# Layer-norm of the attention input rebuilt around a host-transposed copy of x with row statistics broadcast through DRAM

A Trainium2 kernel in raw Bass, reviewed for correctness before it was run.

## The reference

~~~python
import numpy as np
import jax
import jax.numpy as jnp
def _softmax(x, axis=-1):
    return jax.nn.softmax(x, axis=axis)
def _gelu(x):
    return jax.nn.gelu(x, approximate=True)
def _silu(x):
    return jax.nn.silu(x)
def _sigmoid(x):
    return jax.nn.sigmoid(x)
def _layernorm(x, axis=-1, eps=1e-05):
    m = jnp.mean(x, axis=axis, keepdims=True)
    v = jnp.var(x, axis=axis, keepdims=True)
    return (x - m) / jnp.sqrt(v + eps)
def _scatter_add(tgt, idx, src, axis=0):
    return tgt.at[idx].add(src)
def _segment_sum(src, seg, n):
    return jax.ops.segment_sum(src, seg, n)
kernel_name = 'mk_sandwich_d1_jaxref_r8_bfec11'
def setup_inputs(seed: int=0):
    np.random.seed(seed)
    _w = jnp.asarray
    def _L0_attn_setup():
        import jax, jax.numpy as jnp
        import numpy as np
        H = 8
        D = 64
        E = 128
        def sinusoidal_pe(T, d, dtype=jnp.float32):
            pos = jnp.arange(T, dtype=jnp.float32)[:, None]
            div = jnp.exp(jnp.arange(0, d, 2, dtype=jnp.float32) * (-np.log(10000.0) / d))
            ang = pos * div
            pe = jnp.stack([jnp.sin(ang), jnp.cos(ang)], axis=-1).reshape(T, d)
            return pe.astype(dtype)
        key = jax.random.key(seed)
        k1, k2, k3 = jax.random.split(key, 3)
        B, T = (2, 256)
        x = jax.random.normal(k1, (B, T, E), dtype=jnp.float32)
        Wqkv = jax.random.normal(k2, (3 * H * D, E), dtype=jnp.float32) * (1.0 / np.sqrt(E))
        Wo = jax.random.normal(k3, (E, H * D), dtype=jnp.float32) * (1.0 / np.sqrt(H * D))
        return {'x': x, 'Wqkv': Wqkv, 'Wo': Wo}
    _L0_attn_in = _L0_attn_setup()
    def _L0_ffn_setup():
        import jax, jax.numpy as jnp
        import numpy as np
        D_MODEL = 128
        key = jax.random.key(seed)
        k_x, k_w, k_a1, k_a2 = jax.random.split(key, 4)
        x = jax.random.normal(k_x, (4, 256, D_MODEL), dtype=jnp.float32)
        weight = jax.random.normal(k_w, (D_MODEL, D_MODEL), dtype=jnp.float32) * 0.02
        aux_weight1 = jax.random.normal(k_a1, (D_MODEL, D_MODEL), dtype=jnp.float32) * 0.02
        aux_weight2 = jax.random.normal(k_a2, (D_MODEL, D_MODEL), dtype=jnp.float32) * 0.02
        bias = jnp.zeros((D_MODEL,), dtype=jnp.float32)
        return {'x': x, 'weight': weight, 'aux_weight1': aux_weight1, 'aux_weight2': aux_weight2, 'bias': bias}
    _L0_ffn_in = _L0_ffn_setup()
    _d = {'L0_attn_x': _L0_attn_in['x'], 'L0_attn_Wqkv': _L0_attn_in['Wqkv'], 'L0_attn_Wo': _L0_attn_in['Wo'], 'L0_ffn_weight': _L0_ffn_in['weight'], 'L0_ffn_aux_weight1': _L0_ffn_in['aux_weight1'], 'L0_ffn_aux_weight2': _L0_ffn_in['aux_weight2'], 'L0_ffn_bias': _L0_ffn_in['bias']}
    _x0 = _d['L0_attn_x']
    _d['L0_attn_x'] = jax.random.normal(jax.random.fold_in(jax.random.key(seed), 1), (32, 256, 128), dtype=_x0.dtype)
    del _x0
    return _d
def reference(L0_attn_x, L0_attn_Wqkv, L0_attn_Wo, L0_ffn_weight, L0_ffn_aux_weight1, L0_ffn_aux_weight2, L0_ffn_bias):
    def _L0_attn_ref(x, Wqkv, Wo):
        import jax, jax.numpy as jnp
        import numpy as np
        H = 8
        D = 64
        E = 128
        def sinusoidal_pe(T, d, dtype=jnp.float32):
            pos = jnp.arange(T, dtype=jnp.float32)[:, None]
            div = jnp.exp(jnp.arange(0, d, 2, dtype=jnp.float32) * (-np.log(10000.0) / d))
            ang = pos * div
            pe = jnp.stack([jnp.sin(ang), jnp.cos(ang)], axis=-1).reshape(T, d)
            return pe.astype(dtype)
        B, T, _ = x.shape
        qkv = jnp.einsum('bte,fe->btf', x, Wqkv)
        qkv = qkv.reshape(B, T, H, 3 * D)
        q, k, v = jnp.split(qkv, 3, axis=-1)
        q = q.transpose(0, 2, 1, 3)
        k = k.transpose(0, 2, 1, 3)
        v = v.transpose(0, 2, 1, 3)
        pe = sinusoidal_pe(T, D, q.dtype)
        q = q + pe[None, None]
        k = k + pe[None, None]
        causal = jnp.tril(jnp.ones((T, T), dtype=bool))
        scores = jnp.einsum('bhtd,bhsd->bhts', q, k) / jnp.sqrt(jnp.asarray(D, q.dtype))
        scores = jnp.where(causal[None, None], scores, jnp.asarray(-jnp.inf, q.dtype))
        probs = jax.nn.softmax(scores, axis=-1)
        attn = jnp.einsum('bhts,bhsd->bhtd', probs, v)
        out = attn.transpose(0, 2, 1, 3).reshape(B, T, H * D)
        out = jnp.einsum('btf,ef->bte', out, Wo)
        return out
    def _L0_ffn_ref(x, weight, aux_weight1, aux_weight2, bias):
        import jax, jax.numpy as jnp
        import numpy as np
        D_MODEL = 128
        h = jnp.einsum('btc,cd->btd', x, weight)
        h = jnp.einsum('btc,cd->btd', h, aux_weight1)
        h = jnp.einsum('btc,cd->btd', h, aux_weight2)
        return jnp.tanh(h + bias)
    x = L0_attn_x
    x = x + _layernorm(_L0_attn_ref(_layernorm(x, axis=-1), L0_attn_Wqkv, L0_attn_Wo), axis=-1)
    x = x + _layernorm(_L0_ffn_ref(_layernorm(x, axis=-1), L0_ffn_weight, L0_ffn_aux_weight1, L0_ffn_aux_weight2, L0_ffn_bias), axis=-1)
    return x
_drawn_inputs = setup_inputs
def setup_inputs(seed=0):
    import zlib
    import numpy as np
    out = dict(_drawn_inputs(seed))
    spreads = {'L0_ffn_bias': (0.0, 0.1)}
    factors = {}
    for name, (base, spread) in spreads.items():
        noise = np.random.default_rng([zlib.crc32(name.encode()), seed]).standard_normal(out[name].shape)
        drawn = base * np.exp(spread * noise) if base else spread * noise
        out[name] = jnp.asarray(drawn.astype(out[name].dtype))
    for name, factor in factors.items():
        out[name] = (out[name] * factor).astype(out[name].dtype)
    return out
~~~

## The kernel before

This version passed the check below.

Parts that the change does not touch are left out, as marked.

~~~python
from contextlib import ExitStack
import numpy as np
import concourse.bass as bass
from concourse import mybir
ALU = mybir.AluOpType
ACT = mybir.ActivationFunctionType
AX_X = mybir.AxisListType.X
F32 = mybir.dt.float32
F32R = mybir.dt.float32r
BF16 = mybir.dt.bfloat16
P = 128
EPS = 1e-5
MASKED = -3.0e38
HIGHEST = 3.0e38
class Batch:
    def __init__(self, half, parity, total):
        self.half, self.parity, self.total = half, parity, total
    def plus(self, n):
        q, parity = divmod(self.parity + n, 2)
        return Batch(self.half + q, parity, self.total)
    def times(self, k, add=0):
        return self.half * (2 * k) + (k * self.parity + add)
    def is_first(self):
        return isinstance(self.half, int) and 2 * self.half + self.parity == 0
    def is_below(self, n):
        return isinstance(self.half, int) and 2 * self.half + self.parity < n
    def exists(self):
        return not isinstance(self.half, int) or 0 <= 2 * self.half + self.parity < self.total
def wait(eng, sem, value):
    if not isinstance(value, int) or value > 0:
        eng.wait_ge(sem, value)
def constants(T, D):
    pos = np.arange(T, dtype=np.float32)[:, None]
    div = np.exp(np.arange(0, D, 2, dtype=np.float32) * np.float32(-np.log(10000.0) / D))
    ang = (pos * div.astype(np.float32)).astype(np.float32)
    pe = np.stack([np.sin(ang), np.cos(ang)], axis=-1).reshape(T, D).astype(np.float32)
    pe_t = np.concatenate([pe.T, pe.T], axis=0)
    scale = np.float32(D ** -0.5)
    pe_qk = np.concatenate([pe_t * scale, pe_t], axis=1)
    causal = np.where(np.arange(P)[None, :] <= np.arange(P)[:, None], 0.0, MASKED).astype(np.float32)
    mask = np.concatenate([np.zeros((P, P), np.float32), causal], axis=1)
    return np.ascontiguousarray(pe_qk), np.ascontiguousarray(mask), np.eye(P, dtype=np.float32)
def build_block(nc, x, w_qkv_t, w_o_t, w1_t, w2, w3, bias, out, H):
    B, T, E = x.shape
    D = w_o_t.shape[0] // H
    TT = T // P
    PAIRS = H // 2
    F = H * D
    SCALE = float(D) ** -0.5
    assert E == P and TT == 2 and 2 * D == P and PAIRS == 4 and B % 2 == 0 and B >= 10
    SC = T + P
    pe_np, mask_np, ident_np = constants(T, D)
# ... lines 53 to 57 left out
    with ExitStack() as ctx:
        def sb(name, shape, dt=F32):
            return ctx.enter_context(nc.sbuf_tensor(name, shape, dt))
        def ps(name, shape):
            return ctx.enter_context(nc.psum_tensor(name, shape, F32))
        def sem(name):
            return ctx.enter_context(nc.semaphore(name))
# ... lines 65 to 81 left out
        warm = sb("warm", [P, 512], BF16)
        half_power, eps, touched = (sb(n, [P, TT]) for n in ("half_power", "eps", "touched"))
        def two(name, shape, dt=F32):
            return [sb(f"{name}{i}", shape, dt) for i in range(2)]
        def two_dram(name):
            return [nc.dram_tensor(f"{name}{i}", [P, TT, E], F32, kind="Internal").ap() for i in range(2)]
        x_in, x_res = two("x_in", [P, TT, E]), two("x_res", [P, TT, E])
        xn = two("xn", [P, TT, E])
        xt_hi, xt_lo = two("xt_hi", [P, T], F32R), two("xt_lo", [P, T], F32R)
        x_blocks, x_rows, xt = two("x_blocks", [P, TT, E]), two_dram("x_rows"), two("xt", [P, TT, E])
        y_blocks, y_rows = two("y_blocks", [P, TT, E]), two_dram("y_rows")
        vals = two("vals", [P, TT, F])
        heads_t = two("heads_t", [P, PAIRS, T])
        attn, attn_n = two("attn", [P, TT, E]), two("attn_n", [P, TT, E])
        x1, yn = two("x1", [P, TT, E]), two("yn", [P, TT, E])
        yt = two("yt", [P, T])
        ffn_th, ffn_n, x2 = (two(n, [P, TT, E]) for n in ("ffn_th", "ffn_n", "x2"))
        qk = two("qk", [P, 2 * T])
        pt0, pt1 = two("pt0", [P, 2, T]), two("pt1", [P, 2, P])
# ... lines 101 to 107 left out
        warm_set = sem("warm_set")
        qk_made, qk_kept = sem("qk_made"), sem("qk_kept")
        scores_made, scores_seen, max_found, exps_done, inv_found = sem("scores_made"), sem("scores_seen"), sem("max_found"), sem("exps_done"), sem("inv_found")
        scaled, scaled_first = sem("scaled"), [sem(f"scaled_first{k}") for k in range(2)]
        turned, pt0_kept, pt1_kept = sem("turned"), sem("pt0_kept"), sem("pt1_kept")
        turn_begun = sem("turn_begun")
        heads_made, heads_kept = sem("heads_made"), [sem(f"heads_kept{k}") for k in range(2)]
        vals_made, vals_kept = sem("vals_made"), sem("vals_kept")
        x_turned, x_hi_kept, x_lo_kept = sem("x_turned"), sem("x_hi_kept"), sem("x_lo_kept")
        x_blocked, x_sent, x_moved = sem("x_blocked"), [sem(f"x_sent{i}") for i in range(2)], [sem(f"x_moved{i}") for i in range(2)]
        y_blocked, y_sent, y_moved = sem("y_blocked"), [sem(f"y_sent{i}") for i in range(2)], [sem(f"y_moved{i}") for i in range(2)]
        attn_made, attn_kept, x1_made, out_made = sem("attn_made"), sem("attn_kept"), sem("x1_made"), sem("out_made")
        y_turned, y_kept, ffn_made, tanh_done = (sem(n) for n in ("y_turned", "y_kept", "ffn_made", "tanh_done"))
        norms = {}
        for n in ("x", "attn", "y", "ffn"):
            norms[n] = dict(
                stats=sb(f"{n}_stats", [P, TT, 6]), moments=sb(f"{n}_moments", [P, TT, 2]),
                var_eps=sb(f"{n}_var_eps", [P, TT]), rstd=sb(f"{n}_rstd", [P, TT]), stats_taken=sem(f"{n}_stats_taken"),
                centered=sem(f"{n}_centered"), moments_taken=sem(f"{n}_moments_taken"),
# ... lines 127 to 131 left out
        def later(b, k, n):
            q, k = divmod(k + n, 2)
            return b.plus(q), k
        def moves(b, origin):
            return b.half + (1 if b.parity >= origin else 0)
        def wait_moved(eng, b, moved, origin):
            wait(eng, moved[b.parity], moves(b, origin) * 16)
        def turned_x(b):
            return xt[b.parity][:, :, :].rearrange("p t e -> p (t e)")
# ... lines 141 to 152 left out
        def _(sp):
            def rows(dram, b):
                n = b.times(1)
                view = dram[:, n, :, :] if isinstance(n, int) else dram[:, bass.ds(n, 1), :, :]
                return view if isinstance(n, int) else view.rearrange("p a t e -> p (a t) e")
            def load(b, dst, loaded):
                sp.dma_start(dst[b.parity][:, :, :], rows(x_dram, b)).then_inc(loaded[b.parity], 16)
            def load_x(b):
                if not b.exists() or b.is_below(2):
                    return
                wait(sp, norms["x"]["normed"], b.times(1, -1))
                load(b, x_in, x_loaded)
            def load_res(b):
                if not b.exists():
                    return
                wait(sp, x1_made, b.times(1, -1))
                load(b, x_res, res_loaded)
            def send(b, blocks, to, sent):
                for j in range(P // 32):
                    r = slice(32 * j, 32 * (j + 1))
                    place = to[b.parity][:, :, r].rearrange("(i p) t c -> p t i c", p=32)
                    sp.dma_start(place, blocks[b.parity][r, :, :].rearrange("p t (i c) -> p t i c", c=32)).then_inc(sent[b.parity], 16)
            def send_x(b):
                if not b.exists() or b.is_below(2):
                    return
                sp.wait_ge(x_blocked, b.times(1, -1))
                send(b, x_blocks, x_rows, x_sent)
            def read_x(b):
                if not b.exists() or b.is_below(2):
                    return
                sp.wait_ge(x_sent[b.parity], moves(b, 2) * 64)
                sp.dma_start(xt[b.parity][:, :, :], x_rows[b.parity]).then_inc(x_moved[b.parity], 16)
            def send_y(b):
                if not b.exists() or not b.plus(1).exists():
                    return
                sp.wait_ge(y_blocked, b.times(1, 1))
                send(b, y_blocks, y_rows, y_sent)
            def read_y(b):
                if not b.exists() or not b.plus(1).exists():
                    return
                sp.wait_ge(y_sent[b.parity], moves(b, 0) * 64)
                sp.dma_start(yt[b.parity][:, :], y_rows[b.parity].rearrange("p t e -> p (t e)")).then_inc(y_moved[b.parity], 16)
            def store(b):
                if not b.exists():
                    return
                sp.wait_ge(out_made, b.times(1, 1))
                sp.dma_start(rows(out_dram, b), x2[b.parity][:, :, :]).then_inc(stored[b.parity], 16)
            def slot(b, k):
                if k == 0:
                    load_x(b.plus(3))
                    read_y(b.plus(-3))
                    load_res(b.plus(-1))
                    send_x(b.plus(2))
                    send_y(b.plus(-2))
                    read_x(b.plus(2))
                else:
                    store(b.plus(-3))
            load(first, x_in, x_loaded)
            for i in range(2):
                part = slice(i * F, (i + 1) * F)
                sp.dma_start(w_raw[:, part], w_qkv_t[:, part]).then_inc(w_in[i], 16)
            sp.dma_start(pe[:, :], pe_dram).then_inc(pe_in, 16)
            load(first.plus(1), x_in, x_loaded)
            sp.wait_ge(zeros_set, 5)
            for i in range(3):
                sp.dma_start(bias_raw[32 * i:32 * i + 1, :], bias.rearrange("(a n) -> a n", a=1)).then_inc(bias_in, 16)
            sp.dma_start(w1t_sb[:, :], w1_t).then_inc(ffn_in, 16)
            sp.dma_start(w2_sb[:, :], w2).then_inc(ffn_in, 16)
            sp.dma_start(w3_sb[:, :], w3).then_inc(ffn_in, 16)
            for b in range(-3, 4):
                for k in range(2):
# ... lines 224 to 227 left out
            for b in range(B - 4, B + 4):
                for k in range(2):
                    slot(Batch(b // 2, b % 2, B), k)
            sp.wait_ge(stored[0], 16 * (B // 2))
            sp.wait_ge(stored[1], 16 * (B // 2))
        @block.scalar
        def _(act):
            act.wait_ge(zeros_set, 2)
            nc.scalar.activation(touched[:, :], eps[:, :], ACT.Exp)
            act.dma_start(ident[:, :], ident_dram).then_inc(ident_in, 16)
            act.dma_start(w_raw[:, 2 * F:3 * F], w_qkv_t[:, 2 * F:3 * F]).then_inc(w_in[2], 16)
            act.dma_start(mask[:, :], mask_dram).then_inc(mask_in, 16)
            act.dma_start(wo[:, :, :], w_o_t.rearrange("(c f) e -> f c e", f=P)).then_inc(wo_in, 16)
            def round_w(i):
                part = slice(i * F, (i + 1) * F)
# ... lines 243 to 255 left out
            def scale_probs(b):
                if not b.exists():
                    return
                act.wait_ge(inv_found, pairs(b, 0, 1))
                for t, (lo, hi) in enumerate(((0, T), (T, SC))):
                    for h in range(2):
# ... lines 262 to 264 left out
            def keep_vals(b, t):
                if not b.exists():
                    return
                act.wait_ge(vals_made, b.times(2, t + 1))
                wait(act, heads_made, units(b, -2))
                nc.scalar.copy(vals[b.parity][:, t, :], misc_bank[:, :]).then_inc(vals_kept, 1)
            def keep_turned(b, k, j):
                if not b.exists():
                    return
                wait(act, heads_made, units(b, k))
                act.wait_ge(turned, pairs(b, k, j + 1))
                nc.scalar.copy(pt0[j][:, :, :].rearrange("p h (n f c) -> p (h n) f c", n=2, f=2),
                               turned_banks[:, :, 0:T].rearrange("p f (n c) -> p n f c", c=D)).then_inc(pt0_kept, 1)
                nc.scalar.copy(pt1[j][:, :, :].rearrange("p h (f c) -> p h f c", f=2),
                               turned_banks[:, :, T:T + P].rearrange("p f (n c) -> p n f c", c=D)).then_inc(pt1_kept, 1)
            def keep_x_hi(b):
                if not b.exists():
                    return
                if b.is_below(2):
                    act.wait_ge(x_turned, b.times(1, 1))
                else:
                    wait_moved(act, b, x_moved, 2)
                wait(act, qk_made, pairs(b, -2, 0))
                wait(act, vals_made, b.times(2, -2))
                nc.scalar.copy(xt_hi[b.parity][:, :], misc_bank[:, 0:T] if b.is_below(2) else turned_x(b)
                               ).then_inc(x_hi_kept, 1)
            def keep_y_last():
                act.wait_ge(y_turned, 1)
                act.wait_ge(ffn_made, B - 2)
                nc.scalar.copy(yt[1][:, :], misc_bank[:, T:2 * T]).then_inc(y_kept, 1)
            def tanh(b):
                if not b.exists():
                    return
                act.wait_ge(ffn_made, b.times(1, 1))
                wait(act, norms["ffn"]["normed"], b.times(1, -1))
                nc.scalar.activation(ffn_th[b.parity][:, :, :], misc_bank[:, T:2 * T].rearrange("p (t e) -> p t e", t=TT),
                                     ACT.Tanh).then_inc(tanh_done, 1)
            def keep_attn(b):
                if not b.exists():
                    return
                act.wait_ge(attn_made, b.times(1, 1))
                wait(act, norms["attn"]["normed"], b.times(1, -1))
                nc.scalar.copy(attn[b.parity][:, :, :], misc_bank[:, 0:T].rearrange("p (t e) -> p t e", t=TT)
                               ).then_inc(attn_kept, 1)
            def slot(b, k):
                if k == 0:
                    keep_vals(b.plus(-1), 0)
                    exps(b.plus(-1), 1, 1)
                    keep_turned(b.plus(-1), 0, 0)
                    keep_vals(b.plus(-1), 1)
                    keep_turned(b.plus(-1), 0, 1)
                    exps(b, 0, 0)
                    keep_attn(b.plus(-2))
                    exps(b, 0, 1)
                    keep_turned(b.plus(-1), 1, 0)
                    keep_x_hi(b.plus(1))
                    scale_probs(b)
                else:
                    tanh(b.plus(-3))
                    keep_turned(b.plus(-1), 1, 1)
                    exps(b, 1, 0)
            def begin():
                round_w(0)
                keep_x_hi(first)
                round_w(1)
# ... lines 330 to 388 left out
        def _(pool):
            nc.gpsimd.memset(half_power[:, :], -0.5).then_inc(zeros_set, 1)
            nc.gpsimd.memset(eps[:, :], EPS).then_inc(zeros_set, 1)
            nc.gpsimd.memset(warm[:, :], 0.0).then_inc(warm_set, 1)
            nc.gpsimd.memset(bias_raw[:, :], 0.0).then_inc(zeros_set, 1)
            nc.gpsimd.memset(bias_parts[:, :], 0.0).then_inc(zeros_set, 1)
            nc.gpsimd.memset(part_ones[:, :], 0.0).then_inc(zeros_set, 1)
            def make_rstd(name, b):
                n = norms[name]
                pool.wait_ge(n["moments_taken"], b.times(1, 1))
                wait(pool, n["normed"], b.times(1))
                nc.gpsimd.tensor_tensor(n["var_eps"][:, :], n["moments"][:, :, 1], eps[:, :], ALU.add
                                        ).then_inc(n["eps_added"], 1)
                pool.wait_ge(n["eps_added"], b.times(1, 1))
                nc.gpsimd.tensor_tensor(n["rstd"][:, :], n["var_eps"][:, :], half_power[:, :], ALU.pow
                                        ).then_inc(n["rstd_made"], 1)
            def normalise(name, b, source, to):
                n = norms[name]
                mean = n["moments"][:, :, 0:1].to_broadcast([P, TT, E])
                pool.wait_ge(n["rstd_made"], b.times(1, 1))
                nc.gpsimd.tensor_tensor(to[:, :, :], source[:, :, :], mean, ALU.subtract).then_inc(n["centered"], 1)
                pool.wait_ge(n["centered"], b.times(1, 1))
                nc.gpsimd.tensor_tensor(to[:, :, :], to[:, :, :], n["rstd"][:, :].unsqueeze(2).to_broadcast([P, TT, E]),
                                        ALU.mult).then_inc(n["normed"], 1)
            def scale_probs(b, k):
                if not b.exists():
                    return
                pool.wait_ge(inv_found, pairs(b, k, 2))
                for t, (lo, hi) in enumerate(((0, T), (T, SC))):
                    some = probs[k][1][:, :, lo:hi]
                    inv = inv_sum[k][1][:, 2 * t:2 * t + 2].unsqueeze(2).to_broadcast([P, 2, hi - lo])
                    ins = nc.gpsimd.tensor_tensor(some, some, inv, ALU.mult)
                ins.then_inc(scaled, 1)
            def norm_x(b):
                if not b.exists():
                    return
                make_rstd("x", b)
                if b.is_first():
                    return
                if b.is_below(4):
                    wait(pool, x_turned, b.times(1, -1))
                else:
                    pool.wait_ge(x_blocked, b.times(1, -3))
                normalise("x", b, x_in[b.parity], xn[b.parity])
            def rstd_y(b):
                make_rstd("y", b)
            def norm_y(b):
                if not b.exists():
                    return
                make_rstd("y", b)
                wait(pool, y_blocked, b.times(1, -1))
                normalise("y", b, x1[b.parity], yn[b.parity])
            def rstd_ffn(b):
                make_rstd("ffn", b)
            def norm_ffn(b):
                if not b.exists():
                    return
                make_rstd("ffn", b)
                wait(pool, out_made, b.times(1, -1))
                normalise("ffn", b, ffn_th[b.parity], ffn_n[b.parity])
            def make_out(b):
                if not b.exists():
                    return
                pool.wait_ge(norms["ffn"]["normed"], b.times(1, 1))
                pool.wait_ge(x1_made, b.times(1, 1))
                wait(pool, stored[b.parity], b.half * 16)
                nc.gpsimd.tensor_tensor(x2[b.parity][:, :, :], ffn_n[b.parity][:, :, :],
                                        x1[b.parity][:, :, :], ALU.add).then_inc(out_made, 1)
# ... lines 457 to 460 left out
            def make_x1(b):
                if not b.exists():
                    return
                pool.wait_ge(norms["attn"]["normed"], b.times(1, 1))
                pool.wait_ge(res_loaded[b.parity], (b.half + 1) * 16)
                wait(pool, out_made, b.times(1, -1))
                wait(pool, norms["y"]["normed"], b.times(1, -1))
                nc.gpsimd.tensor_tensor(x1[b.parity][:, :, :], attn_n[b.parity][:, :, :],
                                        x_res[b.parity][:, :, :], ALU.add).then_inc(x1_made, 1)
            def slot(b, k):
                if k == 0:
                    rstd_attn(b.plus(-2))
                    make_x1(b.plus(-2))
                    norm_x(b.plus(2))
                    norm_y(b.plus(-2))
                else:
                    scale_probs(b, 0)
                    norm_ffn(b.plus(-3))
                    make_out(b.plus(-3))
                    scale_probs(b, 1)
            def split_bias():
                pool.wait_ge(zeros_set, 5)
                for i in range(3):
                    q = slice(32 * i, 32 * i + 1)
                    nc.gpsimd.memset(part_ones[q, :], 1.0).then_inc(zeros_set, 1)
                    pool.wait_ge(zeros_set, 6 + i)
                pool.wait_ge(bias_in, 16 * 3)
                nc.gpsimd.tensor_copy(bias_hi[:, :], bias_raw[:, :]).then_inc(bias_split, 1)
                pool.wait_ge(bias_split, 1)
                nc.gpsimd.tensor_tensor(bias_rest[:, :], bias_raw[:, :], bias_hi[:, :], ALU.subtract).then_inc(bias_split, 1)
                pool.wait_ge(bias_split, 2)
                nc.gpsimd.tensor_copy(bias_mid[:, :], bias_rest[:, :]).then_inc(bias_split, 1)
                pool.wait_ge(bias_split, 3)
                nc.gpsimd.tensor_tensor(bias_raw[:, :], bias_rest[:, :], bias_mid[:, :], ALU.subtract).then_inc(bias_split, 1)
                pool.wait_ge(bias_split, 4)
                for i, part in enumerate((bias_hi, bias_mid, bias_raw)):
                    q = slice(32 * i, 32 * i + 1)
                    nc.gpsimd.tensor_copy(bias_parts[q, :].rearrange("p (t e) -> p t e", t=TT),
                                          part[q, :].unsqueeze(1).to_broadcast([1, TT, E])).then_inc(bias_ready, 1)
                    pool.wait_ge(bias_ready, i + 1)
            def begin():
                pool.wait_ge(zeros_set, 5)
                norm_x(first)
                norm_x(first.plus(1))
                split_bias()
                norm_x(first.plus(2))
                scale_probs(first, 0)
                scale_probs(first, 1)
                norm_x(first.plus(3))
                scale_probs(first.plus(1), 0)
                scale_probs(first.plus(1), 1)
                rstd_attn(first)
                scale_probs(first.plus(2), 0)
                make_x1(first)
                norm_x(first.plus(4))
                norm_y(first)
                scale_probs(first.plus(2), 1)
            def end():
                rstd_attn(last.plus(-2))
                make_x1(last.plus(-2))
                norm_y(last.plus(-2))
                scale_probs(last, 0)
                norm_ffn(last.plus(-3))
                make_out(last.plus(-3))
                rstd_attn(last.plus(-1))
                make_x1(last.plus(-1))
# ... lines 527 to 536 left out
        def _(dve):
# ... lines 538 to 542 left out
                                                         ALU.mult, ALU.subtract)
                else:
                    ins = nc.vector.tensor_tensor(w_lo[:, part], w_raw[:, part], w_hi[:, part].bitcast(F32), ALU.subtract)
                ins.then_inc(w_lo_made, 1)
            def keep_fused(n):
                dve.wait_ge(fused_pe, n + 1)
                nc.vector.tensor_copy((w12t_sb, wf)[n][:, :], heads_bank[:, n * P:(n + 1) * P]).then_inc(fused_dve, 1)
            def take_stats(name, b, source):
                n = norms[name]
                wait(dve, n["normed"], b.times(1))
                for t in range(TT):
                    ins = nc.vector.bn_stats(n["stats"][:, t, :], source[:, t, :])
                ins.then_inc(n["stats_taken"], 1)
            def wait_stats(name, b):
                if b.exists():
                    dve.wait_ge(norms[name]["stats_taken"], b.times(1, 1))
            def take_moments(name, b):
                if not b.exists():
                    return
# ... lines 562 to 610 left out
            def keep_qk(b, k, j):
# ... lines 612 to 616 left out
                wait(dve, scores_made, pairs(b, k, j - 1))
                nc.vector.tensor_tensor(qk[j][:, :], qk_bank[:, :], pe[:, :], ALU.add).then_inc(qk_kept, 1)
            def invert_sums(b, k, j):
                if not b.exists():
                    return
                dve.wait_ge(exps_done, pairs(b, k, j + 1))
                nc.vector.reciprocal(inv_sum[k][j][:, :], row_sum[k][j][:, :]).then_inc(inv_found, 1)
            def scale_probs(b):
                if not b.exists():
# ... lines 626 to 638 left out
                                      ).then_inc(heads_kept[k], 1)
            def keep_x_lo(b):
                if not b.exists():
                    return
                dve.wait_ge(x_hi_kept, b.times(1, 1))
                wait(dve, qk_made, pairs(b, -2, 0))
                wait(dve, vals_made, b.times(2, -2))
                nc.vector.tensor_tensor(xt_lo[b.parity][:, :], misc_bank[:, 0:T] if b.is_below(2) else turned_x(b),
                                        xt_hi[b.parity][:, :].bitcast(F32), ALU.subtract).then_inc(x_lo_kept, 1)
            def turn_x_blocks(b):
                if not b.exists() or b.is_below(2):
                    return
                dve.wait_ge(norms["x"]["normed"], b.times(1, 1))
                if not b.is_below(4):
                    wait_moved(dve, b.plus(-2), x_moved, 2)
                nc.vector.transpose(x_blocks[b.parity][:, :, :], xn[b.parity][:, :, :]).then_inc(x_blocked, 1)
            def turn_y_blocks(b):
                if not b.exists() or not b.plus(1).exists():
                    return
                dve.wait_ge(norms["y"]["normed"], b.times(1, 1))
                if not b.is_below(2):
                    wait_moved(dve, b.plus(-2), y_moved, 0)
                nc.vector.transpose(y_blocks[b.parity][:, :, :], yn[b.parity][:, :, :]).then_inc(y_blocked, 1)
            def slot(b, k):
                if k == 0:
# ... lines 664 to 677 left out
                else:
# ... lines 679 to 684 left out
                    invert_sums(b, 0, 1)
                    take_moments("y", b.plus(-2))
                    stats_ffn(b.plus(-3))
                    keep_qk(b.plus(1), 0, 0)
                    row_max(b, 1, 1)
                    wait_stats("ffn", b.plus(-3))
                    invert_sums(b, 1, 0)
                    take_moments("ffn", b.plus(-3))
                    keep_heads(b.plus(-1), 1)
                    turn_x_blocks(b.plus(2))
                    keep_qk(b.plus(1), 0, 1)
            def norm_first():
                n = norms["x"]
                dve.wait_ge(n["rstd_made"], 1)
                for t in range(TT):
                    nc.vector.tensor_scalar(xn[0][:, t, :], x_in[0][:, t, :], n["moments"][:, t, 0:1], n["rstd"][:, t:t + 1],
                                            ALU.subtract, ALU.mult).then_inc(n[("centered", "normed")[t]], 1)
            def scale_last():
                dve.wait_ge(scaled, units(last, 1))
# ... lines 704 to 708 left out
                ins.then_inc(scaled, 1)
            def norm_last(name, source, to):
                n = norms[name]
                dve.wait_ge(n["rstd_made"], B)
                for t in range(TT):
                    ins = nc.vector.scalar_tensor_tensor(to[:, t, :], source[:, t, :], n["moments"][:, t, 0:1],
                                                         n["rstd"][:, t:t + 1].to_broadcast([P, E]), ALU.subtract, ALU.mult)
                ins.then_inc(n["normed"], 1)
            def stats_attn_last():
                dve.wait_ge(attn_made, B)
                take_stats("attn", last, qk_bank[:, 0:T].rearrange("p (t e) -> p t e", t=TT))
            def norm_attn_last():
                dve.wait_ge(x1_made, B - 2)
                n = norms["attn"]
                dve.wait_ge(n["rstd_made"], B)
                for t in range(TT):
                    ins = nc.vector.scalar_tensor_tensor(attn_n[1][:, t, :], qk_bank[:, t * E:(t + 1) * E], n["moments"][:, t, 0:1],
                                                         n["rstd"][:, t:t + 1].to_broadcast([P, E]), ALU.subtract, ALU.mult)
                ins.then_inc(n["normed"], 1)
            def norm_y_last():
                dve.wait_ge(y_blocked, B - 2)
# ... lines 730 to 733 left out
            def make_x1_last():
                dve.wait_ge(norms["attn"]["normed"], B)
                dve.wait_ge(res_loaded[1], 16 * (B // 2))
                dve.wait_ge(out_made, B - 2)
                dve.wait_ge(norms["y"]["normed"], B - 2)
                nc.vector.tensor_tensor(x1[1][:, :, :], attn_n[1][:, :, :], x_res[1][:, :, :], ALU.add).then_inc(x1_made, 1)
            def make_out_last():
                dve.wait_ge(norms["ffn"]["normed"], B)
                dve.wait_ge(stored[1], 16 * (B // 2 - 1))
                nc.vector.tensor_tensor(x2[1][:, :, :], ffn_n[1][:, :, :], x1[1][:, :, :], ALU.add).then_inc(out_made, 1)
            def moments(name, b):
                wait_stats(name, b)
                take_moments(name, b)
            def begin():
# ... lines 748 to 760 left out
                keep_qk(first, 0, 1)
                keep_fused(0)
                row_max(first, 0, 0)
                keep_qk(first, 1, 0)
                row_max(first, 0, 1)
                keep_fused(1)
                keep_qk(first, 1, 1)
                invert_sums(first, 0, 0)
                stats_x(first.plus(3))
                turn_x_blocks(first.plus(2))
                row_max(first, 1, 0)
                invert_sums(first, 0, 1)
                keep_qk(first.plus(1), 0, 0)
                row_max(first, 1, 1)
                keep_qk(first.plus(1), 0, 1)
                moments("x", first.plus(3))
                invert_sums(first, 1, 0)
                scale_probs(first)
                row_max(first.plus(1), 0, 0)
                row_max(first.plus(1), 0, 1)
                keep_qk(first.plus(1), 1, 0)
                keep_x_lo(first.plus(2))
                invert_sums(first, 1, 1)
                keep_heads(first, 0)
                keep_qk(first.plus(1), 1, 1)
                row_max(first.plus(1), 1, 0)
                row_max(first.plus(1), 1, 1)
                keep_qk(first.plus(2), 0, 0)
                keep_heads(first, 1)
                invert_sums(first.plus(1), 0, 0)
                turn_x_blocks(first.plus(3))
                stats_x(first.plus(4))
                invert_sums(first.plus(1), 0, 1)
                invert_sums(first.plus(1), 1, 0)
                keep_qk(first.plus(2), 0, 1)
                row_max(first.plus(2), 0, 0)
                scale_probs(first.plus(1))
                invert_sums(first.plus(1), 1, 1)
                keep_qk(first.plus(2), 1, 0)
                row_max(first.plus(2), 0, 1)
# ... lines 801 to 806 left out
                keep_x_lo(first.plus(3))
                invert_sums(first.plus(2), 0, 1)
                norm_attn(first)
                row_max(first.plus(2), 1, 0)
                keep_qk(first.plus(3), 0, 0)
                stats_y(first)
                row_max(first.plus(2), 1, 1)
                keep_qk(first.plus(3), 0, 1)
                moments("y", first)
                turn_x_blocks(first.plus(4))
                invert_sums(first.plus(2), 1, 0)
                keep_heads(first.plus(1), 1)
            def end():
                turn_y_blocks(last.plus(-3))
                row_max(last, 0, 0)
                row_max(last, 0, 1)
                invert_sums(last.plus(-1), 1, 1)
                scale_probs(last.plus(-1))
                keep_qk(last, 1, 0)
# ... lines 826 to 1124 left out
def kernel(L0_attn_x, L0_attn_Wqkv, L0_attn_Wo, L0_ffn_weight, L0_ffn_aux_weight1, L0_ffn_aux_weight2, L0_ffn_bias):
    import numpy as _np
    import concourse.bacc as _bacc
    from concourse import mybir as _mybir
    from concourse.bass_utils import run_bass_kernel_spmd as _run
    B, T, E = L0_attn_x.shape
    H = 8
    D = L0_attn_Wo.shape[1] // H
    w_qkv_t = _np.asarray(L0_attn_Wqkv).reshape(H, 3, D, E).transpose(3, 1, 0, 2).reshape(E, 3 * H * D)
    inputs = {
        "x": L0_attn_x,
        "w_qkv_t": w_qkv_t,
        "w_o_t": _np.asarray(L0_attn_Wo).T,
        "w1_t": _np.asarray(L0_ffn_weight).T,
        "w2": L0_ffn_aux_weight1,
        "w3": L0_ffn_aux_weight2,
        "bias": L0_ffn_bias,
    }
    nc = _bacc.Bacc("TRN2", target_bir_lowering=False, num_devices=1)
    arrays, args = {}, []
    for name, a in inputs.items():
        a = _np.ascontiguousarray(a)
        arrays[f"in_{name}"] = a
        args.append(nc.dram_tensor(f"in_{name}", a.shape, _mybir.dt.from_np(a.dtype), kind="ExternalInput").ap())
    out = nc.dram_tensor("out_x", (B, T, E), _mybir.dt.from_np(_np.dtype("float32")), kind="ExternalOutput").ap()
# ... lines 1150 to 1153 left out
~~~

## The change

From batch 2 on, the attention input no longer goes through a VectorE block transpose and a DRAM round trip of the whole tile. The host supplies `x_t`, already transposed to [E, B, T], and SP loads it into `x_raw`. Only each token's mean and reciprocal deviation go to DRAM and return broadcast over all partitions in `x_all`. GpSimd then applies them in `norm_raw` and writes the normalised transpose into `xt`. This takes the transposes off VectorE.

~~~diff
--- before.py
+++ after.py
@@ -39,9 +39,9 @@
     pe_qk = np.concatenate([pe_t * scale, pe_t], axis=1)
     causal = np.where(np.arange(P)[None, :] <= np.arange(P)[:, None], 0.0, MASKED).astype(np.float32)
     mask = np.concatenate([np.zeros((P, P), np.float32), causal], axis=1)
     return np.ascontiguousarray(pe_qk), np.ascontiguousarray(mask), np.eye(P, dtype=np.float32)
-def build_block(nc, x, w_qkv_t, w_o_t, w1_t, w2, w3, bias, out, H):
+def build_block(nc, x, x_t, w_qkv_t, w_o_t, w1_t, w2, w3, bias, out, H):
     B, T, E = x.shape
     D = w_o_t.shape[0] // H
     TT = T // P
     PAIRS = H // 2
@@ -87,9 +87,10 @@
             return [nc.dram_tensor(f"{name}{i}", [P, TT, E], F32, kind="Internal").ap() for i in range(2)]
         x_in, x_res = two("x_in", [P, TT, E]), two("x_res", [P, TT, E])
         xn = two("xn", [P, TT, E])
         xt_hi, xt_lo = two("xt_hi", [P, T], F32R), two("xt_lo", [P, T], F32R)
-        x_blocks, x_rows, xt = two("x_blocks", [P, TT, E]), two_dram("x_rows"), two("xt", [P, TT, E])
+        x_raw, xt, x_all = two("x_raw", [P, TT, P]), two("xt", [P, TT, P]), two("x_all", [P, P, TT, 2])
+        x_rows = [nc.dram_tensor(f"x_rows{i}", [P, TT * 2], F32, kind="Internal").ap() for i in range(2)]
         y_blocks, y_rows = two("y_blocks", [P, TT, E]), two_dram("y_rows")
         vals = two("vals", [P, TT, F])
         heads_t = two("heads_t", [P, PAIRS, T])
         attn, attn_n = two("attn", [P, TT, E]), two("attn_n", [P, TT, E])
@@ -113,9 +114,10 @@
         turn_begun = sem("turn_begun")
         heads_made, heads_kept = sem("heads_made"), [sem(f"heads_kept{k}") for k in range(2)]
         vals_made, vals_kept = sem("vals_made"), sem("vals_kept")
         x_turned, x_hi_kept, x_lo_kept = sem("x_turned"), sem("x_hi_kept"), sem("x_lo_kept")
-        x_blocked, x_sent, x_moved = sem("x_blocked"), [sem(f"x_sent{i}") for i in range(2)], [sem(f"x_moved{i}") for i in range(2)]
+        raw_loaded, x_sent, x_moved = ([sem(f"{n}{i}") for i in range(2)] for n in ("raw_loaded", "x_sent", "x_moved"))
+        raw_centered, raw_normed = sem("raw_centered"), sem("raw_normed")
         y_blocked, y_sent, y_moved = sem("y_blocked"), [sem(f"y_sent{i}") for i in range(2)], [sem(f"y_moved{i}") for i in range(2)]
         attn_made, attn_kept, x1_made, out_made = sem("attn_made"), sem("attn_kept"), sem("x1_made"), sem("out_made")
         y_turned, y_kept, ffn_made, tanh_done = (sem(n) for n in ("y_turned", "y_kept", "ffn_made", "tanh_done"))
         norms = {}
@@ -159,10 +161,16 @@
                 sp.dma_start(dst[b.parity][:, :, :], rows(x_dram, b)).then_inc(loaded[b.parity], 16)
             def load_x(b):
                 if not b.exists() or b.is_below(2):
                     return
-                wait(sp, norms["x"]["normed"], b.times(1, -1))
+                sp.wait_ge(norms["x"]["normed" if b.is_below(4) else "stats_taken"], b.times(1, -1))
                 load(b, x_in, x_loaded)
+            def load_raw(b):
+                if not b.exists() or b.is_below(2):
+                    return
+                wait(sp, raw_centered, b.times(1, -3))
+                sp.dma_start(x_raw[b.parity][:, :, :], x_t[:, b.times(1), :].rearrange("e (t p) -> e t p", t=TT)
+                             ).then_inc(raw_loaded[b.parity], 16)
             def load_res(b):
                 if not b.exists():
                     return
                 wait(sp, x1_made, b.times(1, -1))
@@ -174,15 +182,20 @@
                     sp.dma_start(place, blocks[b.parity][r, :, :].rearrange("p t (i c) -> p t i c", c=32)).then_inc(sent[b.parity], 16)
             def send_x(b):
                 if not b.exists() or b.is_below(2):
                     return
-                sp.wait_ge(x_blocked, b.times(1, -1))
-                send(b, x_blocks, x_rows, x_sent)
+                sp.wait_ge(norms["x"]["rstd_made"], b.times(1, 1))
+                wait(sp, x_moved[b.parity], (moves(b, 2) - 1) * 16)
+                sp.dma_start(x_rows[b.parity], norms["x"]["moments"][:, :, :].rearrange("p t k -> p (t k)")
+                             ).then_inc(x_sent[b.parity], 16)
             def read_x(b):
                 if not b.exists() or b.is_below(2):
                     return
-                sp.wait_ge(x_sent[b.parity], moves(b, 2) * 64)
-                sp.dma_start(xt[b.parity][:, :, :], x_rows[b.parity]).then_inc(x_moved[b.parity], 16)
+                sp.wait_ge(x_sent[b.parity], moves(b, 2) * 16)
+                wait(sp, raw_normed, b.times(1, -3))
+                sp.dma_start(x_all[b.parity][:, :, :, :].rearrange("q p t k -> q (p t k)"),
+                             x_rows[b.parity].rearrange("p c -> (p c)").unsqueeze(0).to_broadcast([P, P * TT * 2])
+                             ).then_inc(x_moved[b.parity], 16)
             def send_y(b):
                 if not b.exists() or not b.plus(1).exists():
                     return
                 sp.wait_ge(y_blocked, b.times(1, 1))
@@ -199,13 +212,14 @@
                 sp.dma_start(rows(out_dram, b), x2[b.parity][:, :, :]).then_inc(stored[b.parity], 16)
             def slot(b, k):
                 if k == 0:
                     load_x(b.plus(3))
+                    load_raw(b.plus(2))
                     read_y(b.plus(-3))
                     load_res(b.plus(-1))
                     send_x(b.plus(2))
+                    read_x(b.plus(2))
                     send_y(b.plus(-2))
-                    read_x(b.plus(2))
                 else:
                     store(b.plus(-3))
             load(first, x_in, x_loaded)
             for i in range(2):
@@ -282,9 +296,9 @@
                     return
                 if b.is_below(2):
                     act.wait_ge(x_turned, b.times(1, 1))
                 else:
-                    wait_moved(act, b, x_moved, 2)
+                    act.wait_ge(raw_normed, b.times(1, -1))
                 wait(act, qk_made, pairs(b, -2, 0))
                 wait(act, vals_made, b.times(2, -2))
                 nc.scalar.copy(xt_hi[b.parity][:, :], misc_bank[:, 0:T] if b.is_below(2) else turned_x(b)
                                ).then_inc(x_hi_kept, 1)
@@ -315,10 +329,10 @@
                     keep_turned(b.plus(-1), 0, 1)
                     exps(b, 0, 0)
                     keep_attn(b.plus(-2))
                     exps(b, 0, 1)
+                    keep_x_hi(b.plus(1))
                     keep_turned(b.plus(-1), 1, 0)
-                    keep_x_hi(b.plus(1))
                     scale_probs(b)
                 else:
                     tanh(b.plus(-3))
                     keep_turned(b.plus(-1), 1, 1)
@@ -395,13 +409,18 @@
             nc.gpsimd.memset(part_ones[:, :], 0.0).then_inc(zeros_set, 1)
             def make_rstd(name, b):
                 n = norms[name]
                 pool.wait_ge(n["moments_taken"], b.times(1, 1))
-                wait(pool, n["normed"], b.times(1))
+                rstd = n["rstd"][:, :]
+                if name == "x" and not b.is_below(2):
+                    rstd = n["moments"][:, :, 1]
+                    pool.wait_ge(n["rstd_made"], b.times(1))
+                else:
+                    wait(pool, n["normed"], b.times(1))
                 nc.gpsimd.tensor_tensor(n["var_eps"][:, :], n["moments"][:, :, 1], eps[:, :], ALU.add
                                         ).then_inc(n["eps_added"], 1)
                 pool.wait_ge(n["eps_added"], b.times(1, 1))
-                nc.gpsimd.tensor_tensor(n["rstd"][:, :], n["var_eps"][:, :], half_power[:, :], ALU.pow
+                nc.gpsimd.tensor_tensor(rstd, n["var_eps"][:, :], half_power[:, :], ALU.pow
                                         ).then_inc(n["rstd_made"], 1)
             def normalise(name, b, source, to):
                 n = norms[name]
                 mean = n["moments"][:, :, 0:1].to_broadcast([P, TT, E])
@@ -422,15 +441,21 @@
             def norm_x(b):
                 if not b.exists():
                     return
                 make_rstd("x", b)
-                if b.is_first():
-                    return
-                if b.is_below(4):
-                    wait(pool, x_turned, b.times(1, -1))
-                else:
-                    pool.wait_ge(x_blocked, b.times(1, -3))
-                normalise("x", b, x_in[b.parity], xn[b.parity])
+                if b.is_below(2) and not b.is_first():
+                    normalise("x", b, x_in[b.parity], xn[b.parity])
+            def norm_raw(b):
+                if not b.exists() or b.is_below(2):
+                    return
+                to = xt[b.parity]
+                mean, rstd = (x_all[b.parity][:, :, :, k].rearrange("q p t -> q t p") for k in range(2))
+                pool.wait_ge(raw_loaded[b.parity], moves(b, 2) * 16)
+                pool.wait_ge(x_moved[b.parity], moves(b, 2) * 16)
+                pool.wait_ge(x_lo_kept, b.times(1, -1))
+                nc.gpsimd.tensor_tensor(to[:, :, :], x_raw[b.parity][:, :, :], mean, ALU.subtract).then_inc(raw_centered, 1)
+                pool.wait_ge(raw_centered, b.times(1, -1))
+                nc.gpsimd.tensor_tensor(to[:, :, :], to[:, :, :], rstd, ALU.mult).then_inc(raw_normed, 1)
             def rstd_y(b):
                 make_rstd("y", b)
             def norm_y(b):
                 if not b.exists():
@@ -476,8 +501,9 @@
                 else:
                     scale_probs(b, 0)
                     norm_ffn(b.plus(-3))
                     make_out(b.plus(-3))
+                    norm_raw(b.plus(2))
                     scale_probs(b, 1)
             def split_bias():
                 pool.wait_ge(zeros_set, 5)
                 for i in range(3):
@@ -506,15 +532,18 @@
                 norm_x(first.plus(2))
                 scale_probs(first, 0)
                 scale_probs(first, 1)
                 norm_x(first.plus(3))
+                norm_raw(first.plus(2))
                 scale_probs(first.plus(1), 0)
                 scale_probs(first.plus(1), 1)
+                norm_raw(first.plus(3))
                 rstd_attn(first)
                 scale_probs(first.plus(2), 0)
                 make_x1(first)
                 norm_x(first.plus(4))
                 norm_y(first)
+                norm_raw(first.plus(4))
                 scale_probs(first.plus(2), 1)
             def end():
                 rstd_attn(last.plus(-2))
                 make_x1(last.plus(-2))
@@ -548,9 +577,13 @@
                 dve.wait_ge(fused_pe, n + 1)
                 nc.vector.tensor_copy((w12t_sb, wf)[n][:, :], heads_bank[:, n * P:(n + 1) * P]).then_inc(fused_dve, 1)
             def take_stats(name, b, source):
                 n = norms[name]
-                wait(dve, n["normed"], b.times(1))
+                if name == "x" and not b.is_below(3):
+                    before = b.plus(-1)
+                    dve.wait_ge(x_sent[before.parity], moves(before, 2) * 16)
+                else:
+                    wait(dve, n["normed"], b.times(1))
                 for t in range(TT):
                     ins = nc.vector.bn_stats(n["stats"][:, t, :], source[:, t, :])
                 ins.then_inc(n["stats_taken"], 1)
             def wait_stats(name, b):
@@ -644,15 +677,8 @@
                 wait(dve, qk_made, pairs(b, -2, 0))
                 wait(dve, vals_made, b.times(2, -2))
                 nc.vector.tensor_tensor(xt_lo[b.parity][:, :], misc_bank[:, 0:T] if b.is_below(2) else turned_x(b),
                                         xt_hi[b.parity][:, :].bitcast(F32), ALU.subtract).then_inc(x_lo_kept, 1)
-            def turn_x_blocks(b):
-                if not b.exists() or b.is_below(2):
-                    return
-                dve.wait_ge(norms["x"]["normed"], b.times(1, 1))
-                if not b.is_below(4):
-                    wait_moved(dve, b.plus(-2), x_moved, 2)
-                nc.vector.transpose(x_blocks[b.parity][:, :, :], xn[b.parity][:, :, :]).then_inc(x_blocked, 1)
             def turn_y_blocks(b):
                 if not b.exists() or not b.plus(1).exists():
                     return
                 dve.wait_ge(norms["y"]["normed"], b.times(1, 1))
@@ -690,9 +716,8 @@
                     wait_stats("ffn", b.plus(-3))
                     invert_sums(b, 1, 0)
                     take_moments("ffn", b.plus(-3))
                     keep_heads(b.plus(-1), 1)
-                    turn_x_blocks(b.plus(2))
                     keep_qk(b.plus(1), 0, 1)
             def norm_first():
                 n = norms["x"]
                 dve.wait_ge(n["rstd_made"], 1)
@@ -766,9 +791,8 @@
                 keep_fused(1)
                 keep_qk(first, 1, 1)
                 invert_sums(first, 0, 0)
                 stats_x(first.plus(3))
-                turn_x_blocks(first.plus(2))
                 row_max(first, 1, 0)
                 invert_sums(first, 0, 1)
                 keep_qk(first.plus(1), 0, 0)
                 row_max(first, 1, 1)
@@ -787,9 +811,8 @@
                 row_max(first.plus(1), 1, 1)
                 keep_qk(first.plus(2), 0, 0)
                 keep_heads(first, 1)
                 invert_sums(first.plus(1), 0, 0)
-                turn_x_blocks(first.plus(3))
                 stats_x(first.plus(4))
                 invert_sums(first.plus(1), 0, 1)
                 invert_sums(first.plus(1), 1, 0)
                 keep_qk(first.plus(2), 0, 1)
@@ -812,9 +835,8 @@
                 stats_y(first)
                 row_max(first.plus(2), 1, 1)
                 keep_qk(first.plus(3), 0, 1)
                 moments("y", first)
-                turn_x_blocks(first.plus(4))
                 invert_sums(first.plus(2), 1, 0)
                 keep_heads(first.plus(1), 1)
             def end():
                 turn_y_blocks(last.plus(-3))
@@ -1132,8 +1154,9 @@
     D = L0_attn_Wo.shape[1] // H
     w_qkv_t = _np.asarray(L0_attn_Wqkv).reshape(H, 3, D, E).transpose(3, 1, 0, 2).reshape(E, 3 * H * D)
     inputs = {
         "x": L0_attn_x,
+        "x_t": _np.asarray(L0_attn_x).transpose(2, 0, 1),
         "w_qkv_t": w_qkv_t,
         "w_o_t": _np.asarray(L0_attn_Wo).T,
         "w1_t": _np.asarray(L0_ffn_weight).T,
         "w2": L0_ffn_aux_weight1,
~~~

## The check

The check is the build for the chip, then a run in the instruction-level simulator with its race detector on. The run must end, and the outputs must be finite and agree with the reference within bounds. The ways it can end:

A. it passes
B. a data race: two accesses to the same memory (SBUF, PSUM or DRAM) that nothing orders, a PSUM bank conflict among them
C. a semaphore race: a wait that different increments can meet, or an increment or clear that is not ordered with a wait and can change what the wait sees
D. deadlock or hang: instructions wait on each other for ever, whether the build finds the cycle, the simulator stops, or the run times out
E. NaN or inf turns up in an output or on the way
F. wrong values: finite, but they differ from the reference by more than the check allows
G. a read of memory that was never written or still holds another tile's data, or an access out of bounds
H. the build refuses the kernel: no space, an operand or instruction that the hardware rules do not allow, or a check of the builder such as low-precision accumulation
I. the chip stops the program with an error

## The review, before the run

**Order of work across engines in `begin()` (highest risk).** The producer of `xt` has moved. Before, batch 2 went from Pool's `norm_x(first.plus(2))` through `turn_x_blocks` and SP to `x_moved`. All of that sat ahead of Pool's `scale_probs(first, 0)` and `scale_probs(first, 1)`. Now `raw_normed` is incremented only in Pool's `norm_raw`, whose first call follows both of those and `norm_x(first.plus(3))`.

The counter helper `pairs` is hidden, but its uses fix it as 4b + 2k + n. For example, `pairs(b, -2, 0)` guards a buffer last used by batch b-2.

- Pool `scale_probs(first, 1)` waits `inv_found` ≥ `pairs(b, k, 2)` = 0 + 2 + 2 = 4.
- `inv_found` rises by one per `invert_sums`. VectorE's `begin()` issues (0,0), (0,1) and (1,0). Then come `scale_probs(first)`, two `row_max`, `keep_qk(first.plus(1), 1, 0)`, **`keep_x_lo(first.plus(2))`**, and only then `invert_sums(first, 1, 1)`, the fourth.
- `keep_x_lo` for batch 2 waits `x_hi_kept` ≥ `b.times(1, 1)` = 3.
- The third `x_hi_kept` is ScalarE's `keep_x_hi` for batch 2, which waits `act.wait_ge(raw_normed, b.times(1, -1))` = 1.
- `raw_normed` = 1 needs Pool's `norm_raw(first.plus(2))`, which stands behind `scale_probs(first, 1)`.

The ring is Pool (`inv_found` ≥ 4, holds 3) → VectorE (`x_hi_kept` ≥ 3, holds 2) → ScalarE (`raw_normed` ≥ 1, holds 0) → Pool. Each engine runs its program in order. Pool's `begin()` is shown whole, no other increment of these counters appears, and the diff leaves `keep_x_lo(first.plus(2))` in place. Nothing opens the ring. The steady loop does place `norm_raw(b.plus(2))` before `scale_probs(b, 1)`; the prologue does not for batches 2 and 3.

**Dynamic index.** `load_raw` uses `x_t[:, b.times(1), :]`, while `rows` takes `bass.ds(n, 1)` whenever n is not an int. Inside a runtime loop this index would be an expression. If plain indexing refuses it, the build stops first. The code shown does not settle this.

**Moments buffer.** There is one buffer. VectorE writes it, Pool overwrites column 1 after `eps_added`, and SP reads it after `rstd_made` ≥ b+1. The next `take_stats` waits `x_sent` of b-1, so the DMA has finished. For b = 2 it waits `normed` ≥ 2, which only batches 0 and 1 raise. Safe.

**`var_eps`.** Reuse is held by `rstd_made` ≥ b. Safe.

**`x_in`.** Batches 2 and 3 wait `normed` ≥ 1 and 2. Later ones wait `stats_taken` ≥ b-1, which covers batch b-2. Safe.

**`x_rows`.** The write waits `x_moved` ≥ (moves-1)·16 and the read waits `x_sent` ≥ moves·16. A send is now one DMA of 16, not four. Safe.

**`x_raw`, `x_all`.** Reloads wait `raw_centered` and `raw_normed` ≥ b-3, exactly batch b-2's count. Safe.

**`xt`.** It is overwritten after `x_lo_kept` ≥ b-1, which also implies ScalarE's earlier read through `x_hi_kept`. The in-place multiply waits `raw_centered` ≥ b-1. Safe.

**Statistics chain in the prologue.** `stats_x(first.plus(3))` needs SP's `send_x` of batch 2, which needs `rstd_made` ≥ 3. Pool reaches that before its first `scale_probs`. No cycle there.

**Layout.** `x_all[q, p, t, k]` viewed as q t p matches `x_raw[e, t, p]` with token t·128 + p, as the mask and positional table need. The broadcast DMA reads 512 contiguous floats per partition. Mean is k = 0 and rstd is k = 1. No unwritten bytes are read.

**Numerics.** The formula and fp32 path are unchanged: subtract, then multiply by var_eps^-0.5. Safe.

**Least trust:** the place of `norm_raw(first.plus(2))` in Pool's `begin()`, set against `keep_x_lo(first.plus(2))` before `invert_sums(first, 1, 1)` on VectorE.

A 5%, B 3%, C 2%, D 70%, E 1%, F 2%, G 1%, H 15%, I 1%

Forecast: D.

## The result

The version deadlocked.

~~~text
DeadlockException: Deadlock detected!
simulate(): machine quiescent with 7 timeline(s) still parked — deadlock:
  core 0 I-2704: parked on SemWait { wait: SyncWait { sync_type: semaphore, id: 129, ant_name: Some("inv_found"), wait_mode: sem_ge_imm, wait_value: Some(4), wait_reg: None }, receive_overhead_ns: 35 }
  core 0 I-2705: parked on DeviceAcquire { device: Engine { engine: Pool, component: WAIT_STAGE }, role: OTHER, parts: DeviceParts { mask: 65535, mode: 0 } }
  core 0 I-2707: parked on DeviceAcquire { device: Engine { engine: Pool, component: WAIT_STAGE }, role: OTHER, parts: DeviceParts { mask: 65535, mode: 0 } }
  core 0 I-4384: parked on SemWait { wait: SyncWait { sync_type: semaphore, id: 143, ant_name: Some("x_hi_kept"), wait_mode: sem_ge_imm, wait_value: Some(3), wait_reg: None }, receive_overhead_ns: 11 }
  core 0 I-7428: parked on SemWait { wait: SyncWait { sync_type: semaphore, id: 138, ant_name: Some("heads_kept0"), wait_mode: sem_ge_imm, wait_value: Some(1), wait_reg: None }, receive_overhead_ns: 12 }
  core 0 I-760: parked on SemWait { wait: SyncWait { sync_type: semaphore, id: 152, ant_name: Some("raw_normed"), wait_mode: sem_ge_imm, wait_value: Some(1), wait_reg: None }, receive_overhead_ns: 4 }
  core 0 I-78: parked on SemWait { wait: SyncWait { sync_type: semaphore, id: 170, ant_name: Some("x_rstd_made"), wait_mode: sem_ge_imm, wait_value: Some(4), wait_reg: None }, receive_overhead_ns: 0 }
  Core 0: PL waits for DVE, DVE waits for ACT, ACT waits for PL.
  Core 0: PL is stuck at I-2704 (TensorTensor, kernel.py:439): inv_found (Sem129) is 3 and must be >= 4. DVE I-4387 (Reciprocal, kernel.py:656) would add 1, but comes 2 instructions after I-4384, where DVE is stuck; 124 more instructions would add to it.
  Core 0: DVE is stuck at I-4384 (EventSemaphore, just before kernel.py:679): x_hi_kept (Sem143) is 2 and must be >= 3. ACT I-761 (TensorCopy, kernel.py:303) would add 1, but comes 1 instruction after I-760, where ACT is stuck; 29 more instructions would add to it.
  Core 0: ACT is stuck at I-760 (EventSemaphore, just before kernel.py:303): raw_normed (Sem152) is 0 and must be >= 1. PL I-2716 (TensorTensor, kernel.py:457) would add 1, but comes 7 instructions after I-2704, where PL is stuck; 29 more instructions would add to it.
  Core 0: SP is stuck at I-78 (DMACopy, kernel.py:188): x_rstd_made (Sem170) is 3 and must be >= 4. PL I-2710 (TensorTensor, kernel.py:422) would add 1, but comes 4 instructions after I-2704, where PL is stuck; 28 more instructions would add to it.
[cut]
~~~

## The repair

A later version passed the same check. Against the failing version:

~~~diff
--- before.py
+++ after.py
@@ -525,24 +525,24 @@
                                           part[q, :].unsqueeze(1).to_broadcast([1, TT, E])).then_inc(bias_ready, 1)
                     pool.wait_ge(bias_ready, i + 1)
             def begin():
                 pool.wait_ge(zeros_set, 5)
                 norm_x(first)
                 norm_x(first.plus(1))
                 split_bias()
                 norm_x(first.plus(2))
                 scale_probs(first, 0)
+                norm_raw(first.plus(2))
                 scale_probs(first, 1)
                 norm_x(first.plus(3))
-                norm_raw(first.plus(2))
                 scale_probs(first.plus(1), 0)
+                norm_raw(first.plus(3))
                 scale_probs(first.plus(1), 1)
-                norm_raw(first.plus(3))
                 rstd_attn(first)
                 scale_probs(first.plus(2), 0)
                 make_x1(first)
                 norm_x(first.plus(4))
                 norm_y(first)
                 norm_raw(first.plus(4))
                 scale_probs(first.plus(2), 1)
             def end():
                 rstd_attn(last.plus(-2))
~~~

## Why

**The fault.** The change hands the production of `xt` to Pool's `norm_raw`, and places the first call of it in Pool's `begin()` too late. The order there is `scale_probs(first, 0)`, `scale_probs(first, 1)`, `norm_x(first.plus(3))`, `norm_raw(first.plus(2))`. Three waits close a ring, each standing in its own engine's stream ahead of the increment that another engine needs.

- **Pool.** `scale_probs(first, 1)` comes first, and `norm_raw(first.plus(2))` later. The former runs `pool.wait_ge(inv_found, pairs(b, k, 2))`. The message gives its bound as 4 and the count as 3.
- **VectorE.** `begin()` issues `invert_sums` for (0,0), (0,1) and (1,0) of the first batch, which gives the 3. Next in question is `keep_x_lo(first.plus(2))`, and only after it `invert_sums(first, 1, 1)`, the fourth. `keep_x_lo` runs `dve.wait_ge(x_hi_kept, b.times(1, 1))`, which for batch 2 is 3; the count is 2.
- **ScalarE.** `keep_x_hi` for batch 2 runs `act.wait_ge(raw_normed, b.times(1, -1))`, which is 1, before the copy that would make `x_hi_kept` 3. `raw_normed` is 0, and its first increment is in `norm_raw(first.plus(2))`, behind Pool's stuck wait.

So Pool waits for VectorE, VectorE for ScalarE, and ScalarE for Pool, as the tool states: "PL waits for DVE, DVE waits for ACT, ACT waits for PL."

Two other parked waits are victims. SP wants `x_rstd_made` at 4, which is `send_x` for batch 3; that count comes from `norm_x(first.plus(3))`, behind Pool's stuck wait. The wait for `heads_kept0` ≥ 1 needs `keep_heads(first, 0)`, which follows VectorE's stuck wait.

Before the change, batch 2's path left Pool at `norm_x(first.plus(2))`, ahead of both `scale_probs` calls. VectorE's `turn_x_blocks(first.plus(2))` stood ahead of its own `keep_x_lo(first.plus(2))`. No later Pool instruction stood in that path.

**The repair.** The line that opens the ring is `norm_raw(first.plus(2))`, moved between `scale_probs(first, 0)` and `scale_probs(first, 1)`. The call ahead of it needs only `inv_found` ≥ 2, and 3 was reached. The inputs of `norm_raw` for batch 2 do not depend on the later Pool code: `send_x` needs `x_rstd_made` ≥ 3, given by `norm_x(first.plus(2))`. SP had already gone past batch 2's send and read to batch 3's send in the failing run. With `raw_normed` at 1, ScalarE copies, VectorE passes `keep_x_lo`, the fourth `inv_found` arrives, and Pool goes on. This is a cure: the order of dependence is put right and no wait is dropped.

The repair also moves `norm_raw(first.plus(3))` ahead of `scale_probs(first.plus(1), 1)`. That has nothing to do with the printed ring, whose one `norm_raw` call is batch 2's. On VectorE, `invert_sums(first.plus(1), 1, 1)`, the eighth, stands before `keep_x_lo(first.plus(3))`, so the same three-way ring does not recur there by that route. ScalarE's prologue and TensorE's program lie largely in parts left out, so whether this second move was needed for another ring or only matches the steady loop is not settled. No run with `norm_raw(first.plus(2))` alone moved is shown.

The later version passed with the rest of the change as it was, so the `x_rows`, `x_all`, `x_in` and moments handling, the layout, and the `x_t[:, b.times(1), :]` index all stood the check.

## On a chip

Yes: each engine would stop at the same semaphore wait, since the three waits depend only on program order and counts, and the run would end in a timeout. This rests on the code and on the Trainium skill's "Debugging Trainium Hangs" page, which lists an unsatisfiable set of semaphore waits among the causes of a hang; no chip run is shown.

## The review in hindsight

The review forecast D and named the ring in full, with the values the tool later printed: `inv_found` 3 of 4, `x_hi_kept` 2 of 3, `raw_normed` 0 of 1. The deciding step was to ask where the new producer of `xt` stands in Pool's `begin()`, and then to follow its consumers back through ScalarE and VectorE to the increment Pool itself waits for. It also recovered the hidden counter `pairs` from its uses, and the printed bound of 4 agrees.

One statement is loose. Of the old path it says "All of that sat ahead of Pool's `scale_probs(first, 0)` and `scale_probs(first, 1)`". Only `norm_x(first.plus(2))` stood on Pool. `turn_x_blocks` was in VectorE's stream and the transfers in SP's; what mattered is that none of them stood behind those Pool calls. The conclusion does not depend on the looser wording.

The doubt over the dynamic index, the one ground the review names for a refused build, turned out unfounded: the version was built and reached `simulate()`.

## What to carry to other kernels

When a step moves from one in-order engine to another, list the waits that now stand ahead of it in the new engine's stream, and follow each to its increment through every engine between. Do this for the hand-written prologue and epilogue separately from the steady loop: here the loop placed `norm_raw` before the second `scale_probs`, and the prologue did not do so for batches 2 and 3. A ring needs only one wait on each engine placed ahead of the increment the next one needs, so write the count reached beside the count required at each of them.
